# A change to a kernel

A Trainium2 kernel in raw Bass. Each change is traced through the code before it is run; then its result is given, and at the end why.

## The inputs

From the reference program:

~~~python
kernel_name = 'mk_gnn_preln_d1_gnn_r8_da88e5'
~~~

The reference program's inputs, by name, type and shape:

~~~text
x: float32 [12500, 128]
src: int32 [412500]
dst: int32 [412500]
edge_attr_64: float32 [412500, 64]
L0_gnn_Wn: float32 [128, 128]
L0_gnn_bn: float32 [128]
L0_gnn_Wq: float32 [128, 128]
L0_gnn_bq: float32 [128]
L0_gnn_Wk: float32 [128, 128]
L0_gnn_bk: float32 [128]
L0_gnn_Wv: float32 [128, 128]
L0_gnn_bv: float32 [128]
L0_gnn_We: float32 [64, 128]
L0_gnn_be: float32 [128]
L0_gnn_A1: float32 [384, 128]
L0_gnn_b1: float32 [128]
L0_gnn_A2: float32 [128, 8]
L0_gnn_b2: float32 [8]
L0_gnn_gamma: float32 [128]
L0_gnn_beta: float32 [128]
~~~

## The kernel

This version passes the check below. Parts that the changes do not touch are left out, as marked.

~~~python
from collections import namedtuple
from contextlib import ExitStack
import concourse.bass as bass
from concourse import mybir
P = 128
PER = 8
GE = P * PER
UNROLL = 4
COPIES = 4
HALF = PER // 2
WIN = 64
EPS = 1e-5
# ... lines 13 to 16 left out
UNIT = 4
# ... lines 18 to 22 left out
PAIR = 2 * UNITS
RING = 9
BITS = 3
BATCH = 3
# ... lines 27 to 39 left out
Scores = namedtuple("Scores", "h u_rows lo_b q_rows q_rest q_bits onehot low mid raised kept ps_lo ps_z ps_s ps_sum u_in q_in "
                              "lo_ready lo_spread one_ready z_ready low_ready mid_ready s_ready raised_ready kept_ready sum_made scored q_chain")
def run_steps(eng, first, loop_from, loop_to, last, step):
# ... lines 43 to 48 left out
    for s in range(loop_to + 1, last + 1):
        step(s, s % UNROLL)
def known(s):
    return isinstance(s, int)
def at_least(s, n):
    return (not known(s)) or s >= n
def count(s, u, unit, ahead=0):
    g, v = s + ahead, (u + ahead) % UNROLL
    if known(s):
        return unit * (g // UNROLL + 1)
    return (g - v) * (unit // UNROLL) + unit
def gnn_layer(nc, x, src, dst, edge, Wn, bn, Wq, bq, Wk, bk, Wv, bv, We, be, A1, b1, A2, b2,
# ... lines 61 to 63 left out
    H = A2.shape[1]
# ... lines 65 to 72 left out
    NT = TR + 1
    NPAD = NT * P
    NBK = NT + 1
# ... lines 76 to 81 left out
    assert E % GE and N % P and NT % 2 == 0 and PAIR // 2 == RING
# ... lines 83 to 87 left out
    def nodes_of(table, t, n):
        if known(t) and t == TR and table.shape[0] < NPAD:
# ... lines 90 to 92 left out
    with ExitStack() as ctx:
        def sb(name, shape, dt=F32):
            return ctx.enter_context(nc.sbuf_tensor(name, shape, dt))
        def sem(name):
            return ctx.enter_context(nc.semaphore(name))
# ... lines 98 to 117 left out
        a2_at = sb("a2_at", [P, BATCH, COLS])
        b2_at = sb("b2_at", [P, 1])
        same_edge = sb("same_edge", [P, BATCH * UNIT])
# ... lines 121 to 131 left out
        with ExitStack() as st:
# ... lines 133 to 202 left out
            def tiles(s):
                return 2 if known(s) and s == NSTEP else NB
            def upto_last(s):
                return (not known(s)) or 0 <= s <= NSTEP
            def node_steps(eng, step):
                run_steps(eng, -3, UNROLL + 1, LOOP_END, NSTEP, step)
            with nc.Block() as block:
                @block.gpsimd
                def _(pool):
# ... lines 212 to 226 left out
                    nc.gpsimd.memset(same_edge[:], 1.0).then_inc(made, 1)
# ... lines 228 to 238 left out
                    edge_of = same_edge[:].rearrange("p (r c) -> p r c", r=BATCH)
                    nc.gpsimd.affine_select(out=edge_of, in_=edge_of, compare_op=ALU.is_ge, fill=0.0,
                                            base=0, pattern=[[-H, BATCH], [-COLS, UNIT]], channel_multiplier=1).then_inc(made, 1)
                    pool.wait_ge(made, N_FILLED + 6)
                    nc.gpsimd.affine_select(out=edge_of, in_=edge_of, compare_op=ALU.is_ge, fill=0.0,
                                            base=H - 1, pattern=[[H, BATCH], [COLS, UNIT]], channel_multiplier=-1).then_inc(made, 1)
# ... lines 245 to 264 left out
                def _(sp):
                    row = lambda v: v.rearrange("(a d) -> a d", a=1).to_broadcast([P, v.shape[0]])
                    col = lambda v: v.rearrange("(d a) -> d a", a=1)
                    def load_x(s, u):
                        if known(s) and s == NSTEP:
# ... lines 270 to 295 left out
                    for c in range(UNIT):
                        for m in range(BATCH):
# ... lines 298 to 303 left out
                    def step(s, u):
# ... lines 305 to 307 left out
                        if known(s) and s < 0:
# ... lines 309 to 321 left out
                    sp.wait_ge(last_emptied, 16 * PIECES * -(-PART // TAIL) + 16 * UNIT * BATCH)
# ... lines 323 to 325 left out
                def _(pe):
# ... lines 327 to 340 left out
                    def turn(s, u):
# ... lines 342 to 344 left out
                        for k in range(tiles(s)):
                            last = pe.transpose(ps_t[:, u % 2, k * P:(k + 1) * P], xn[:, u % 2, k, :], ident[:])
                        last.then_inc(turned, 1)
                    def project(s, u):
                        pe.wait_ge(hT_ready, s + 1)
                        if known(s) and s == 0:
# ... lines 351 to 365 left out
                    for c in range(CH):
                        pe.matmul(ps_w[:, 0, c * P:(c + 1) * P], dmin[:, c:c + 1].to_broadcast([P, P]), ident[:],
                                  start=True, stop=True)
                        last = pe.matmul(ps_w[:, 1, c * P:(c + 1) * P], dspan[:, c:c + 1].to_broadcast([P, P]), ident[:],
                                         start=True, stop=True)
                    last.then_inc(span_turned, 1)
# ... lines 372 to 410 left out
                def _(dve):
# ... lines 412 to 455 left out
                    def weights_of():
# ... lines 457 to 467 left out
                        for m in range(BATCH):
# ... lines 469 to 478 left out
                    def step(s, u):
                        if known(s) and LOOP_END < s <= LOOP_END + 2 * CH:
# ... lines 481 to 483 left out
                        if known(s) and s == -1:
# ... lines 485 to 487 left out
                        if known(s) and s == -2:
# ... lines 489 to 503 left out
        def group_edges(s):
            return TAIL0 if known(s) and s == LAST else s * GE
        def in_group(s, n):
            return (not known(s)) or 0 <= s + n < NG
        def one_by_one(lo, hi, step):
            for s in range(lo, hi):
                step(s, s % UNROLL)
        def looped(eng, lo, hi, step):
            assert lo % UNROLL == 0 and (hi - lo) % UNROLL == 0
            with eng.Fori(0, (hi - lo) // UNROLL) as i:
                for k in range(UNROLL):
                    step(i * UNROLL + (lo + k), k)
        LOOPS_END = UNROLL * (LAST // UNROLL)
        def group_steps(eng, step):
            one_by_one(0, UNROLL, step)
            looped(eng, UNROLL, LOOPS_END, step)
            one_by_one(LOOPS_END, NG, step)
        NP = NT // 2
        PU = PAIR // 2
        HELD = NT * PART
        def has_pair(i, k):
            return (not known(i)) or 0 <= i * PU + k < NP * PU
        def past_pair(i, k):
            return (not known(i)) or i * PU + k >= 0
        def pair_at(i, k):
            return i + k // PU, k % PU
        def load_unit(sp, o, i, k):
            if not has_pair(i, k):
                return
            g = i * PU + k
            if past_pair(i, k - RING):
                sp.wait_ge(o.z_ready, g - (RING - 1))
                sp.sem_inc(passed, 1)
            sp.dma_start(o.u_rows[:, k % RING, :, :],
                         slots_tab[o.h][bass.ds(i * (2 * CAP) + k * (UNIT * P), UNIT * P), :].rearrange("(c p) f -> p c f", p=P)[:, :, D:D + U0]
                         ).then_inc(o.u_in[k % RING], 16)
            if k == 3:
                load_q(sp, o, i, 1)
            if k == 8 and has_pair(i, k + 1):
                load_q(sp, o, i + 1, 0)
        def load_q(sp, o, i, b):
            if past_pair(i, -PU):
# ... lines 546 to 551 stand in the diff
            if past_pair(i, k - n):
# ... lines 553 to 559 stand in the diff
            if past_pair(i, k - n):
                pe.wait_ge(o.mid_ready, g - (n - 1))
            for c in range(UNIT):
                pe.matmul(o.ps_z[:, k % n, c, :], o.u_rows[:, k % RING, c, 1:U0], ident[:], is_transpose=True,
                          start=(c == 0), stop=False, skip_group_check=True)
            if k == 0:
                pe.wait_ge(o.q_chain, i * 8 + 4)
            if k == 4:
                pe.wait_ge(o.q_chain, i * 8 + 8)
            pe.wait_ge(o.one_ready, g + 1)
            for b, c0, c1 in (((0, 0, UNIT),) if k < 4 else ((1, 0, UNIT),) if k > 4 else ((0, 0, 2), (1, 2, UNIT))):
                for m in range(BITS):
# ... lines 572 to 578 stand in the diff
                act.wait_ge(o.z_ready, i * PU - 4 + 4 * b)
                act.wait_ge(o.q_chain, i * 8 + 4 * b)
            elif b:
                act.wait_ge(o.q_chain, 4)
            nc.scalar.activation(o.q_bits[:, b, 0, :], o.q_rows[:, b, :], ACT.Copy).then_inc(o.q_chain, 1)
        def q_left(dve, o, i, b):
            dve.wait_ge(o.q_chain, i * 8 + (4 * b + 1))
            nc.vector.tensor_tensor(o.q_rest[:], o.q_rows[:, b, :], o.q_bits[:, b, 0, :], ALU.subtract).then_inc(o.q_chain, 1)
        def q_middle(act, o, i, b):
            act.wait_ge(o.q_chain, i * 8 + (4 * b + 2))
            nc.scalar.activation(o.q_bits[:, b, 1, :], o.q_rest[:], ACT.Copy).then_inc(o.q_chain, 1)
        def q_last(dve, o, i, b):
            dve.wait_ge(o.q_chain, i * 8 + (4 * b + 3))
            nc.vector.tensor_tensor(o.q_bits[:, b, 2, :], o.q_rest[:], o.q_bits[:, b, 1, :], ALU.subtract).then_inc(o.q_chain, 1)
        def q_on_act(act, o, i, k):
            if k == 0:
                q_top(act, o, i, 1)
            if k == 1:
                q_middle(act, o, i, 1)
            if k == 5 and has_pair(i, PU):
                q_top(act, o, i + 1, 0)
            if k == 6 and has_pair(i, PU):
                q_middle(act, o, i + 1, 0)
        def q_on_dve(dve, o, i, k):
            if k == 0:
                q_left(dve, o, i, 1)
            if k == 1:
                q_last(dve, o, i, 1)
            if k == 5 and has_pair(i, PU):
                q_left(dve, o, i + 1, 0)
            if k == 6 and has_pair(i, PU):
                q_last(dve, o, i + 1, 0)
        def batch_at(i, k):
            return i * (PU // BATCH) + k // BATCH
        def heads(pe, o, i, k):
            g, n, m = i * PU + k, o.mid.shape[1], k % BATCH
            pe.wait_ge(o.mid_ready, g + 1)
            if m == 0 and past_pair(i, k - BATCH):
                pe.wait_ge(o.raised_ready, batch_at(i, k))
            if k == 1 and o.ps_sum is o.ps_s and past_pair(i, -PU):
                pe.wait_ge(o.scored, i)
# ... lines 620 to 646 stand in the diff
            act.wait_ge(o.z_ready, g + 1)
            if past_pair(i, k - n):
                act.wait_ge(o.mid_ready, g - (n - 1))
            nc.scalar.activation(o.low[:, k % n, :, :], o.ps_z[:, k % o.ps_z.shape[1], :, :], ACT.Copy, scale=SLOPE
                                 ).then_inc(o.low_ready, 1)
        def local_ids(dve, o, i, k):
# ... lines 653 to 663 stand in the diff
                                    ).then_inc(o.one_ready, 1)
        def leaky_z(dve, o, i, k):
# ... lines 666 to 672 stand in the diff
            def tmp(name, shape, dt=F32):
                return st.enter_context(nc.sbuf_tensor(name, shape, dt))
            def psum(name, shape):
                return st.enter_context(nc.psum_tensor(name, shape, F32))
            src_c = tmp("src_c", [P, 2, SEG, PER], I32)
            dst_c = tmp("dst_c", [P, 2, SEG, PER], I32)
            lo_all = tmp("lo_all", [P, NG, PER], BF16)
            rel_all = tmp("rel_all", [P, NG, PER], BF16)
            bkt_all = tmp("bkt_all", [P, NG, PER], BF16)
            bkt_i = tmp("bkt_i", [P, SEG, PER], I32)
            edges = tmp("edges", [P, UNROLL, PER, P])
            mixed = tmp("mixed", [P, 2, PER, P])
            hot = tmp("hot", [P, 2, PER, NBK], BF16)
            twos = tmp("twos", [P, 2, HALF, NBK], BF16)
            held = tmp("held", [P, PER, NBK + PER])
            alike = tmp("alike", [P, PER, PER])
            base = tmp("base", [P, NBK])
            slot_f = tmp("slot_f", [P, UNROLL, PER])
            slot_i = tmp("slot_i", [P, UNROLL, PER], I32)
            rows = tmp("rows", [P, UNROLL, PER, RW])
            limit = tmp("limit", [P, PER])
# ... lines 694 to 699 left out
            o = Scores(h=0,
                       u_rows=tmp("u_rows0", [P, RING, UNIT, U0]), lo_b=tmp("lo_b0", [P, 3, UNIT], BF16),
# ... lines 702 to 704 left out
                       raised=tmp("raised0", [P, P]), kept=tmp("kept0", [P, P]),
                       ps_lo=psum("ps_lo0", [P, 1, UNIT, P]), ps_z=psum("ps_z0", [P, 1, UNIT, P]), ps_s=ps_s0, ps_sum=ps_s0,
                       u_in=[sem(f"u_in0_{r}") for r in range(RING)], q_in=[sem("q_in0_0"), sem("q_in0_1")],
                       lo_ready=sem("lo_ready0"), lo_spread=sem("lo_spread0"), one_ready=sem("one_ready0"), z_ready=sem("z_ready0"),
                       low_ready=sem("low_ready0"), mid_ready=sem("mid_ready0"), s_ready=sem("s_ready0"),
                       raised_ready=sem("raised_ready0"), kept_ready=sem("kept_ready0"), sum_made=sem("sum_made0"), scored=sem("scored0"), q_chain=sem("q_chain0"))
# ... lines 711 to 742 left out
            def both_steps(eng, step):
# ... lines 744 to 747 left out
                with eng.Fori(1, NP - 1) as i:
                    four(i)
                four(NP - 1)
            with nc.Block() as block:
                @block.sync
                def _(sp):
# ... lines 754 to 790 left out
                    def load_both(s, u, i, units):
                        load(s, u)
                        for k in units:
                            load_unit(sp, o, *pair_at(i, k + LEAD))
# ... lines 795 to 849 left out
                def _(pe):
                    def turn_half(s, u, b):
# ... lines 852 to 856 left out
                        for k in range(HALF):
                            last = pe.transpose(ps_e[:, k, :], edges[:, u, HALF * b + k, :], ident[:])
                        last.then_inc(half_turned, 1)
                    def rank(s, u):
# ... lines 861 to 863 left out
                        for j in range(HALF):
                            pe.matmul(ps_rank[:, 0:NBK], before_b[:], twos[:, u % 2, j, :], start=(j == 0), stop=False,
                                      skip_group_check=True)
                        for j in range(HALF):
                            last = pe.matmul(ps_rank[:, NBK:2 * NBK], ones_b[:], twos[:, u % 2, j, :], start=False,
                                             stop=(j == HALF - 1), skip_group_check=True)
                        last.then_inc(rank_made, 1)
                    def make_rows(s, u, k):
# ... lines 872 to 877 left out
                        for j in (2 * k, 2 * k + 1):
                            last = pe.matmul(ps_row[:, k % 2, j % 2, :], mixed[:, u % 2, j, :], win[:, u, :], start=True, stop=True)
                        last.then_inc(row_made, 1)
# ... lines 881 to 892 left out
                    def unit(i, k):
                        if past_pair(i, k - 1):
                            heads(pe, o, *pair_at(i, k - 1))
                        if has_pair(i, k + 1):
                            spread_lo(pe, o, *pair_at(i, k + 1))
                        if k % BATCH == 1 and past_pair(i, k - 4):
                            sum_heads(pe, o, *pair_at(i, k - 4))
                        make_z(pe, o, i, k)
# ... lines 901 to 923 left out
                    with pe.If(flag):
# ... lines 925 to 930 left out
                        spread_lo(pe, o, 0, 0)
                        both_steps(pe, both)
                        heads(pe, o, NP - 1, PU - 1)
                        sum_heads(pe, o, NP - 1, PU - 1)
                        one_by_one(BOTH + UNROLL * NP, NG, step)
                @block.scalar
                def _(act):
# ... lines 938 to 963 left out
                    def unit(i, k):
                        if k % BATCH == 0 and past_pair(i, k - 1):
                            raise_heads(act, o, *pair_at(i, k - 1))
# ... lines 967 to 989 left out
                    with act.If(flag):
# ... lines 991 to 999 left out
                        raise_heads(act, o, NP - 1, PU - 1)
                        one_by_one(BOTH + UNROLL * NP, NG, step)
                @block.vector
                def _(dve):
# ... lines 1004 to 1098 left out
                    def unit(i, k):
                        if has_pair(i, k + 1):
                            one_of(dve, o, *pair_at(i, k + 1))
                        leaky_z(dve, o, i, k)
                        if k % BATCH == 0 and past_pair(i, k - 1):
                            keep_heads(dve, o, *pair_at(i, k - 1))
                        if k == 1 and past_pair(i, -PU):
                            take_scores(dve, o, i - 1)
                        q_on_dve(dve, o, i, k)
                        if has_pair(i, k + 2):
                            local_ids(dve, o, *pair_at(i, k + 2))
# ... lines 1110 to 1119 left out
                    with dve.If(flag):
# ... lines 1121 to 1145 left out
                        local_ids(dve, o, 0, 0)
                        local_ids(dve, o, 0, 1)
                        one_of(dve, o, 0, 0)
# ... lines 1149 to 1151 left out
                        keep_heads(dve, o, NP - 1, PU - 1)
                        take_scores(dve, o, NP - 1)
                        one_by_one(BOTH + UNROLL * NP, NG, step)
# ... lines 1155 to 1174 left out
        def nine_steps(eng, step):
            for k in range(PU):
                step(0, k)
            with eng.Fori(1, NP - 1) as i:
                for k in range(PU):
                    step(i, k)
            for k in range(PU):
                step(NP - 1, k)
# ... lines 1183 to 1194 left out
        def has(i, k):
            return (not known(i)) or 0 <= i * PAIR + k < NU
        def past(i, k):
            return (not known(i)) or i * PAIR + k >= 0
# ... lines 1199 to 1211 left out
        with ExitStack() as st:
# ... lines 1213 to 1217 left out
            inside = tmp("inside", [P, NT * CHUNKS])
            top = tmp("top", [P, 1])
            top_all = tmp("top_all", [P, 1])
            shift = tmp("shift", [P, 1])
            total = tmp("total", [P, 1])
            total_all = tmp("total_all", [P, 1])
            inv = tmp("inv", [P, 1])
            VRING = 9
            v_rows = tmp("v_rows", [P, VRING, UNIT, U0])
            spot = tmp("spot", [P, 2, UNIT, P])
            apart = tmp("apart", [P, 2, P])
            minus = tmp("minus", [P, NT * CHUNKS])
            x_rows = tmp("x_rows", [P, 2, D])
            xb = tmp("xb", [P, 2, D])
            y_sb = tmp("y_sb", [P, D])
            y_stats = tmp("y_stats", [P, 6])
            y_mv = tmp("y_mv", [P, 2])
            y_std = tmp("y_std", [P, 1])
            y_rstd = tmp("y_rstd", [P, 1])
            y_g = tmp("y_g", [P, D])
            o_sb = tmp("o_sb", [P, 2, D])
# ... lines 1239 to 1244 stand in the diff
                           onehot=tmp("onehot", [P, 3, UNIT, P], BF16), low=tmp("low", [P, 3, UNIT, P]), mid=tmp("mid", [P, 3, UNIT, P]),
                           raised=tmp("raised", [P, P]), kept=tmp("kept", [P, P]),
# ... lines 1247 to 1255 stand in the diff
        top_spread = sem("top_spread")
        shifted = sem("shifted")
        exp_ready = sem("exp_ready")
        sum_spread = sem("sum_spread")
        divisor = sem("divisor")
        v_in = [sem(f"v_in{r}") for r in range(VRING)]
        xr_in = [sem("xr_in0"), sem("xr_in1")]
        spot_ready = sem("spot_ready")
        minus_ready = sem("minus_ready")
        apart_ready = sem("apart_ready")
        last_ready = sem("last_ready")
        y_made = sem("y_made")
        y_part = sem("y_part")
        y_chain = sem("y_chain")
        y_std_ready = sem("y_std_ready")
        xb_ready = sem("xb_ready")
        o_ready = sem("o_ready")
        o_out = [sem("o_out0"), sem("o_out1")]
        with ExitStack() as st:
            def tmp(name, shape, dt=F32):
                return st.enter_context(nc.sbuf_tensor(name, shape, dt))
# ... lines 1277 to 1323 left out
            with ExitStack() as ps2:
                sp_z = ps2.enter_context(nc.psum_tensor("sp_z", [P, 2, PER, P], F32))
                sp_e = ps2.enter_context(nc.psum_tensor("sp_e", [P, HALF, P], F32))
                sp_s = ps2.enter_context(nc.psum_tensor("sp_s", [P, 512], F32))
            with ExitStack() as ps2:
                sp_src = ps2.enter_context(nc.psum_tensor("sp_src", [P, PER, P], F32))
                sp_x = ps2.enter_context(nc.psum_tensor("sp_x", [P, PER, P], F32))
# ... lines 1331 to 1357 left out
        with nc.Block() as block:
            @block.sync
            def _(sp):
                def load_values(i, k):
# ... lines 1362 to 1373 left out
                    if k % UNITS == 0:
# ... lines 1375 to 1378 left out
                        if known(t) and t == TR:
# ... lines 1380 to 1423 left out
            def _(pool):
                def add_beta(i, k):
# ... lines 1426 to 1431 left out
                    n = NREM if known(t) and t == TR else P
# ... lines 1433 to 1474 left out
                    pool.wait_ge(f_in, 16 * (COPIES + 1) * (t + 1))
                    nc.gpsimd.tensor_tensor(sxb[0:n, :], sx[0:n, :], beta_b[0:n, :], ALU.add).then_inc(f_chain, 1)
                def with_gather():
                    nc.gpsimd.memset(zeros[:], 0.0).then_inc(sl_made, 1)
                    group_steps(pool, gather1)
                    pool.wait_ge(sl_scored, 3 * NG)
                    nc.gpsimd.memset(earlier[:], 1.0).then_inc(sl_made, 1)
                    pool.wait_ge(sl_made, 2)
                    nc.gpsimd.affine_select(out=earlier[:], in_=earlier[:], compare_op=ALU.is_gt, fill=0.0,
                                            base=0, pattern=[[-1, P]], channel_multiplier=1).then_inc(sl_made, 1)
                    pool.wait_ge(sl_sums, 1)
                    nc.gpsimd.partition_all_reduce(sl_top[:, 1:2], sl_top[:, 0:1], P, RMAX).then_inc(sl_sums, 1)
                    pool.wait_ge(sl_sums, 6)
                    nc.gpsimd.partition_all_reduce(sl_total[:, 1:2], sl_total[:, 0:1], P, RADD).then_inc(sl_sums, 1)
                    pool.wait_ge(sl_zeroed, 16 * COPIES * (ZROWS // P))
                    gather2(0, 0)
                    group_steps(pool, step2)
                    pool.wait_ge(added, 16 * PER * NG)
                    for t in range(NT):
                        beta3(t)
                branches(pool, with_slots, with_gather)
# ... lines 1496 to 1508 stand in the diff
                    g, b = i * PAIR + k, k // UNITS % 2
                    pe.wait_ge(spot_ready, g + 1)
                    pe.wait_ge(last_ready, g + 1)
                    if k % UNITS == 0 and past(i, k - PAIR):
                        pe.wait_ge(y_chain, i * 10 + (5 * b - 9))
                    for c in range(UNIT):
                        last = pe.matmul(ps_y[:, b, 0:D], spot[:, k % 2, c, :], v_rows[:, k % VRING, c, 0:D],
                                         start=(k % UNITS == 0 and c == 0), stop=(k % UNITS == UNITS - 1 and c == UNIT - 1),
# ... lines 1517 to 1527 stand in the diff
                    if at_least(s, 1):
                        pe.wait_ge(sl_edgeT, s)
                    for k in range(HALF):
                        last = pe.transpose(sp_e[:, k, :], sl_edges[:, u, 2 * k:2 * k + 2, :].rearrange("p j f -> p (j f)"), ident[:])
                    last.then_inc(sl_turned, 1)
                def z1(s, u):
                    pe.wait_ge(sl_edgeT, s + 1)
                    pe.wait_ge(g_in[u], count(s, u, 32 * PER))
                    if at_least(s, 2):
                        pe.wait_ge(sl_mid_ready, s * 2 - 2)
                    for b in range(2):
                        lo = DE * b
                        pe.matmul(sp_z[:, u % 2, HALF * b:HALF * (b + 1), :].rearrange("p k e -> p (k e)"), w2[lo:lo + DE, :],
                                  edgeT[lo:lo + DE, u % 2, :, :].rearrange("p k e -> p (k e)"),
                                  start=True, stop=False, skip_group_check=True)
                        for k in range(HALF):
                            pe.matmul(sp_z[:, u % 2, HALF * b + k, :], kv_rows[:, u, 2 * k + b, D:2 * D], ident[:],
                                      start=False, stop=False, skip_group_check=True)
                            last = pe.matmul(sp_z[:, u % 2, HALF * b + k, :], sl_q[:, u, 2 * k + b, :], ident[:],
                                             start=False, stop=(k == HALF - 1), skip_group_check=True)
                        last.then_inc(sl_z, 1)
                def heads1(s, u):
# ... lines 1550 to 1552 left out
                    for b in range(2):
                        for k in range(HALF):
                            j = 2 * k + b
                            last = pe.matmul(sp_s[:, j * H:(j + 1) * H], sl_mid[:, u % 2, HALF * b + k, :], a2[:], start=True, stop=True)
                    last.then_inc(sl_s, 1)
# ... lines 1558 to 1562 left out
                def spread_src(s, u):
                    pe.wait_ge(src_float, s + 1)
                    for b in range(2):
                        if at_least(s, 1):
                            pe.wait_ge(counted, s * 2 - (1 - b))
                        for j in range(HALF * b, HALF * (b + 1)):
                            last = pe.matmul(sp_src[:, j, :], src_f[:, u, j:j + 1].to_broadcast([P, P]), ident[:], start=True, stop=True)
                        last.then_inc(src_spread, 1)
                def combine(s, u):
                    for b in range(2):
                        pe.wait_ge(same_ready, s * 2 + (b + 1))
                        pe.wait_ge(weighed, s * 2 + (b + 1))
                        if at_least(s, 1):
                            pe.wait_ge(x_copied, s * 2 - (1 - b))
                        for j in range(HALF * b, HALF * (b + 1)):
                            last = pe.matmul(sp_x[:, j, :], same[:, u % 2, j, :], w_rows[:, u % 2, j, :], start=True, stop=True)
                        last.then_inc(x_made, 1)
                def step2(s, u):
                    if in_group(s, 1):
                        spread_src(s + 1, (u + 1) % UNROLL)
                    combine(s, u)
                def with_gather():
                    turn1(0, 0)
                    group_steps(pe, step1)
                    spread_src(0, 0)
                    group_steps(pe, step2)
                branches(pe, with_slots, with_gather)
            @block.scalar
            def _(act):
# ... lines 1592 to 1599 stand in the diff
                    t = i * 2 + (k // UNITS - 1)
                    act.wait_ge(y_chain, t * 5 + 3)
                    nc.scalar.activation(y_std[:], y_mv[:, 1:2], ACT.Sqrt, bias=eps[:, 0:1]).then_inc(y_std_ready, 1)
                def store(i, k):
                    if k % UNITS != UNITS - 1 or not past(i, k - UNITS):
                        return
                    t, b = i * 2 + (k // UNITS - 1), (k // UNITS - 1) % 2
                    act.wait_ge(o_ready, t + 1)
                    act.dma_start(out[bass.ds(t * P, P), :], o_sb[:, b, :]).then_inc(o_out[b], 16)
                def place_last(i, k):
                    g, c = i * PAIR + k, UNIT - 1
                    act.wait_ge(v_in[k % VRING], ring_count(i, k, VRING))
                    nc.scalar.activation(apart[:, k % 2, :], iota_f[:], ACT.Abs, scale=-1.0,
                                         bias=v_rows[:, k % VRING, c, D:D + 1]).then_inc(apart_ready, 1)
                    if past(i, k - 2):
                        act.wait_ge(y_part, g - 1)
                    act.wait_ge(apart_ready, g + 1)
                    nc.scalar.activation(spot[:, k % 2, c, :], apart[:, k % 2, :], ACT.Relu,
                                         scale=minus[:, bass.ds(column(i, k, c), 1)],
                                         bias=weight[:, bass.ds(column(i, k, c), 1)]).then_inc(last_ready, 1)
                def sum_step(i, k):
# ... lines 1621 to 1625 left out
                def with_slots():
                    q_top(act, o, 0, 0)
                    q_middle(act, o, 0, 0)
                    nine_steps(act, score_step)
                    raise_heads(act, o, NP - 1, PU - 1)
# ... lines 1631 to 1691 left out
                    copy_sums(s, u)
                def store3(t):
                    n = P if t < TR else NREM
                    act.wait_ge(f_chain, 10 * t + 6)
                    nc.scalar.activation(s_std[0:n, 0:1], s_mv[0:n, 1:2], ACT.Sqrt, bias=eps[0:n, 0:1]).then_inc(f_chain, 1)
                    act.wait_ge(f_chain, 10 * t + 10)
                    act.dma_start(out[t * P:t * P + n, :], so[0:n, :]).then_inc(f_out, 16)
                def with_gather():
                    copy_edges(0, 0)
                    group_steps(act, step1)
                    act.wait_ge(sl_sums, 2)
                    nc.scalar.mul(sl_shift[:], sl_top[:, 1:2], -1.0 / H).then_inc(sl_sums, 1)
                    act.wait_ge(sl_sums, 3)
                    nc.scalar.activation(sl_weight[:], sl_score[:], ACT.Exp, bias=sl_shift[:, 0:1], scale=1.0 / H).then_inc(sl_sums, 1)
                    act.wait_ge(sl_sums, 6)
                    prepare2(0, 0)
                    group_steps(act, step2)
                    for t in range(NT):
                        store3(t)
                    act.wait_ge(f_out, 16 * NT)
                branches(act, with_slots, with_gather)
# ... lines 1713 to 1727 stand in the diff
                    for h in range(PIECES):
                        op = nc.vector.tensor_tensor(inside[:, h * HELD:(h + 1) * HELD].rearrange("p (t c) -> p t c", c=PART),
                                                     slot_of[:].rearrange("p (a c) -> p a c", a=1).to_broadcast([P, NT, PART]),
                                                     cnt[:, 0:NT, h].rearrange("p (t a) -> p t a", a=1).to_broadcast([P, NT, PART]),
                                                     ALU.is_lt)
                    op.then_inc(mask_chain, 1)
                    dve.wait_ge(mask_chain, 1)
                    nc.vector.tensor_scalar(weight[:], inside[:], 3e38, -3e38, ALU.mult, ALU.add).then_inc(mask_chain, 1)
                    dve.wait_ge(mask_chain, 2)
                    nc.vector.tensor_tensor(score[:], score[:], weight[:], ALU.add).then_inc(mask_chain, 1)
                    dve.wait_ge(mask_chain, 3)
                    nc.vector.tensor_reduce(top[:], score[:], AX_X, ALU.max).then_inc(mask_chain, 1)
                def place(i, k):
                    g = i * PAIR + k
                    dve.wait_ge(v_in[k % VRING], ring_count(i, k, VRING))
                    if past(i, k - 2):
                        dve.wait_ge(y_part, g - 1)
                    for c in range(UNIT - 1):
                        op = nc.vector.tensor_scalar(spot[:, k % 2, c, :], iota_f[:], v_rows[:, k % VRING, c, D:D + 1],
                                                     weight[:, bass.ds(column(i, k, c), 1)], ALU.is_equal, ALU.mult)
                    op.then_inc(spot_ready, 1)
                def finish(i, k, part_of):
# ... lines 1750 to 1763 left out
                        dve.wait_ge(y_chain, t * 5 + 3)
                        nc.vector.scalar_tensor_tensor(y_g[:], y_sb[:], y_mv[:, 0:1], gamma_b[:], ALU.subtract, ALU.mult
                                                       ).then_inc(y_chain, 1)
                    elif part_of == 5:
                        dve.wait_ge(y_std_ready, t + 1)
                        nc.vector.reciprocal(y_rstd[:], y_std[:]).then_inc(y_chain, 1)
                    elif part_of == 6:
                        dve.wait_ge(y_chain, t * 5 + 5)
                        dve.wait_ge(xb_ready, t + 1)
                        if (not known(t)) or t >= 2:
                            dve.wait_ge(o_out[b], (t - b) * 8)
                        nc.vector.scalar_tensor_tensor(o_sb[:, b, :], y_g[:], y_rstd[:, 0:1], xb[:, b, :], ALU.mult, ALU.add
                                                       ).then_inc(o_ready, 1)
                def sum_step(i, k):
                    if has(i, k + 1):
                        place(*unit_at(i, k + 1))
                    if has(i, k) and past(i, k - UNITS):
                        if 1 <= k % UNITS <= 6:
                            finish(i, k, k % UNITS)
                def with_slots():
                    for k in range(3):
# ... lines 1785 to 1790 stand in the diff
                    keep_heads(dve, o, NP - 1, PU - 1)
                    take_scores(dve, o, NP - 1)
                    mask_scores()
                    dve.wait_ge(sum_spread, 1)
                    nc.vector.reciprocal(inv[:], total_all[:]).then_inc(divisor, 1)
                    dve.wait_ge(divisor, 1)
                    place(0, 0)
                    unit_steps(dve, sum_step)
                    for part_of in range(1, 7):
                        finish(NT // 2, part_of, part_of)
                def leaky1(s, u):
                    if at_least(s, 2):
                        dve.wait_ge(sl_s, s - 1)
                    for b in range(2):
                        dve.wait_ge(sl_low_ready, s * 2 + (b + 1))
                        h0, h1 = HALF * b, HALF * (b + 1)
                        nc.vector.tensor_tensor(sl_mid[:, u % 2, h0:h1, :], sl_low[:, u % 2, h0:h1, :], sp_z[:, u % 2, h0:h1, :],
                                                ALU.max).then_inc(sl_mid_ready, 1)
                def head_sum1(s, u):
                    dve.wait_ge(sl_s, s + 1)
                    nc.vector.tensor_tensor(sl_head[:], sp_s[:, 0:PER * H].rearrange("p (j h) -> p j h", j=PER), b2_rep[:, 0:PER, :],
# ... lines 1812 to 1903 left out
~~~

## The check

Each version is built for the chip and then run in the instruction-level simulator with its race detector on. The run must end, and the outputs must be finite and agree with the reference within bounds. A version can fail by a data race, a semaphore race, a deadlock, NaN or inf, wrong values, a read of memory that it has not written, or a refusal by the build. The simulator fills memory that was never written with NaN and refuses most reads of bytes that still belong to an earlier tile. The race detector takes semaphore waits and drains, with what follows from them, as order. Queue order serves between TensorE's matmuls and transposes, except in the row-tile case below; on another engine it does not order a compute instruction's write after an earlier compute instruction's read, whatever the distance. It also counts as data races, when nothing orders them, two engines on one PSUM bank and 32-partition quadrant, reads included; two matmuls from different row tiles of one tiling mode into one bank and quadrant; and two Pool instructions in which different Q7 cores both read or both write the same 16 partitions, the cores being counted from each operand's start partition. A wait on an engine's compute instruction covers its earlier compute instructions. Most reads of SBUF or PSUM bytes last written under another tensor's name are refused, padding included.

## Change 1, to the kernel above

~~~diff
--- before.py
+++ after.py
@@ -546,6 +546,16 @@
                 sp.wait_ge(o.q_chain, i * 8 + (4 * b - 6))
                 sp.sem_inc(passed, 1)
             sp.dma_start(o.q_rows[:, b, :], q_tab[bass.ds(i * (2 * P) + b * P, P), :]).then_inc(o.q_in[b], 16)
+        def spread_count(o, i, k):
+            g = i * PU + k
+            if o.h == 0:
+                return g + 1
+            return 1 if known(i) and g < 3 else g - 1
+        def heads_count(o, i, k):
+            return i * PU + k + (1 if o.h == 0 else 3)
+        def sum_count(o, i, k):
+            n = i * (PU // BATCH) + k // BATCH
+            return n + 1 if o.h == 0 else n * BATCH + 8
         def spread_lo(pe, o, i, k):
             g, n = i * PU + k, o.ps_lo.shape[1]
             pe.wait_ge(o.lo_ready, g + 1)
@@ -553,7 +563,9 @@
                 pe.wait_ge(o.one_ready, g - (n - 1))
             for c in range(UNIT):
                 last = pe.matmul(o.ps_lo[:, k % n, c, :], o.lo_b[:, k % 3, c:c + 1].to_broadcast([P, P]), ident_b[:], start=True, stop=True)
-            last.then_inc(o.lo_spread, 1)
+            if o.h == 0:
+                last.then_inc(o.lo_spread, 1)
+            return last
         def make_z(pe, o, i, k):
             g, n = i * PU + k, o.ps_z.shape[1]
             pe.wait_ge(o.u_in[k % RING], i * 16 + 16)
@@ -572,7 +584,9 @@
                     last = pe.matmul(o.ps_z[:, k % n, c0:c1, :].rearrange("p c e -> p (c e)"), o.q_bits[:, b, m, :],
                                      o.onehot[:, k % 3, c0:c1, :].rearrange("p c e -> p (c e)"), start=False,
                                      stop=(c1 == UNIT and m == BITS - 1), skip_group_check=True)
-            last.then_inc(o.z_ready, 1)
+            if o.h == 0:
+                last.then_inc(o.z_ready, 1)
+            return last
         def q_top(act, o, i, b):
             act.wait_ge(o.q_in[b], i * 16 + 16)
             if past_pair(i, -PU):
@@ -620,27 +634,31 @@
             for c in range(UNIT):
                 last = pe.matmul(o.ps_s[c * COLS:(c + 1) * COLS, 0:P], a2_at[:, m, :], o.mid[:, k % n, c, :],
                                  start=(m == 0), stop=(m == BATCH - 1), skip_group_check=True)
-            last.then_inc(o.s_ready, 1)
+            if o.h == 0:
+                last.then_inc(o.s_ready, 1)
+            return last
         def sum_heads(pe, o, i, k):
             at, w = k // BATCH * BATCH * UNIT, BATCH * UNIT
             own = o.ps_sum is not o.ps_s
             pe.wait_ge(o.kept_ready, batch_at(i, k) + 1)
             if own and k // BATCH == 0 and past_pair(i, -PU):
                 pe.wait_ge(o.scored, i)
-            pe.matmul(o.ps_sum[:, P + at:P + at + w], o.kept[:], same_edge[:], start=own, stop=True, skip_group_check=True
-                      ).then_inc(o.sum_made, 1)
+            last = pe.matmul(o.ps_sum[:, P + at:P + at + w], o.kept[:], same_edge[:], start=own, stop=True, skip_group_check=True)
+            if o.h == 0:
+                last.then_inc(o.sum_made, 1)
+            return last
         def raise_heads(act, o, i, k):
-            act.wait_ge(o.s_ready, i * PU + k // BATCH * BATCH + BATCH)
+            act.wait_ge(o.s_ready, heads_count(o, i, k // BATCH * BATCH + BATCH - 1))
             if past_pair(i, k - BATCH):
                 act.wait_ge(o.kept_ready, batch_at(i, k))
             nc.scalar.activation(o.raised[:], o.ps_s[:, 0:P], ACT.Identity, bias=b2_at[:, 0:1]).then_inc(o.raised_ready, 1)
         def keep_heads(dve, o, i, k):
             dve.wait_ge(o.raised_ready, batch_at(i, k) + 1)
             if past_pair(i, k - BATCH):
-                dve.wait_ge(o.sum_made, batch_at(i, k))
+                dve.wait_ge(o.sum_made, sum_count(o, i, k - BATCH))
             nc.vector.scalar_tensor_tensor(o.kept[:], o.raised[:], SLOPE, o.raised[:], ALU.mult, ALU.max).then_inc(o.kept_ready, 1)
         def take_scores(dve, o, i):
-            dve.wait_ge(o.sum_made, i * (PU // BATCH) + PU // BATCH)
+            dve.wait_ge(o.sum_made, sum_count(o, i, PU - 1))
             nc.vector.tensor_copy(score[:, bass.ds(i * CHUNKS + o.h * HELD, CHUNKS)], o.ps_sum[:, P:P + CHUNKS]).then_inc(o.scored, 1)
         def scale_z(act, o, i, k):
             g, n = i * PU + k, o.low.shape[1]
@@ -653,11 +671,11 @@
             g = i * PU + k
             dve.wait_ge(o.u_in[k % RING], i * 16 + 16)
             if past_pair(i, k - 3):
-                dve.wait_ge(o.lo_spread, g - 2)
+                dve.wait_ge(o.lo_spread, spread_count(o, i, k - 3))
             nc.vector.tensor_copy(o.lo_b[:, k % 3, :], o.u_rows[:, k % RING, :, 0]).then_inc(o.lo_ready, 1)
         def one_of(dve, o, i, k):
             g = i * PU + k
-            dve.wait_ge(o.lo_spread, g + 1)
+            dve.wait_ge(o.lo_spread, spread_count(o, i, k))
             if past_pair(i, k - 3):
                 dve.wait_ge(o.z_ready, g - 2)
             nc.vector.tensor_scalar(o.onehot[:, k % 3, :, :], o.ps_lo[:, k % o.ps_lo.shape[1], :, :], part[:, 0:1], None, ALU.is_equal
@@ -666,7 +684,7 @@
             g, n = i * PU + k, o.mid.shape[1]
             dve.wait_ge(o.low_ready, g + 1)
             if past_pair(i, k - n):
-                dve.wait_ge(o.s_ready, g - (n - 1))
+                dve.wait_ge(o.s_ready, heads_count(o, i, k - n))
             nc.vector.tensor_tensor(o.mid[:, k % n, :, :], o.low[:, k % o.low.shape[1], :, :], o.ps_z[:, k % o.ps_z.shape[1], :, :], ALU.max
                                     ).then_inc(o.mid_ready, 1)
         with ExitStack() as st:
@@ -1239,6 +1257,7 @@
             with ExitStack() as ps1:
                 def psum1(name, shape):
                     return ps1.enter_context(nc.psum_tensor(name, shape, F32))
+                stepped = sem("stepped")
                 o = Scores(h=1,
                            u_rows=tmp("u_rows", [P, RING, UNIT, U0]), lo_b=tmp("lo_b", [P, 3, UNIT], BF16), q_rows=tmp("q_rows", [P, 2, D]),
                            q_rest=tmp("q_rest", [P, D]), q_bits=tmp("q_bits", [P, 2, BITS, D], BF16),
@@ -1247,9 +1266,9 @@
                            ps_lo=psum1("ps_lo", [P, 3, UNIT, P]), ps_z=psum1("ps_z", [P, 3, UNIT, P]), ps_s=psum1("ps_s", [P, 512]),
                            ps_sum=psum1("ps_sum", [P, 512]),
                            u_in=[sem(f"u_in{r}") for r in range(RING)], q_in=[sem("q_in0"), sem("q_in1")],
-                           lo_ready=sem("lo_ready"), lo_spread=sem("lo_spread"), one_ready=sem("one_ready"), z_ready=sem("z_ready"),
-                           low_ready=sem("low_ready"), mid_ready=sem("mid_ready"), s_ready=sem("s_ready"),
-                           raised_ready=sem("raised_ready"), kept_ready=sem("kept_ready"), sum_made=sem("sum_made"), scored=sem("scored"), q_chain=sem("q_chain"))
+                           lo_ready=sem("lo_ready"), lo_spread=stepped, one_ready=sem("one_ready"), z_ready=stepped,
+                           low_ready=sem("low_ready"), mid_ready=sem("mid_ready"), s_ready=stepped,
+                           raised_ready=sem("raised_ready"), kept_ready=sem("kept_ready"), sum_made=stepped, scored=sem("scored"), q_chain=sem("q_chain"))
             with ExitStack() as ps1:
                 ps_y = ps1.enter_context(nc.psum_tensor("ps_y", [P, 2, 512], F32))
         mask_chain = sem("mask_chain")
@@ -1496,13 +1515,15 @@
             @block.tensor
             def _(pe):
                 def score_step(i, k):
-                    if has_pair(i, k + 2):
-                        spread_lo(pe, o, *pair_at(i, k + 2))
+                    if has_pair(i, k + 3):
+                        spread_lo(pe, o, *pair_at(i, k + 3))
                     if has_pair(i, k + 1):
-                        make_z(pe, o, *pair_at(i, k + 1))
-                    if k % BATCH == 2 and past_pair(i, k - 5):
-                        sum_heads(pe, o, *pair_at(i, k - 5))
-                    heads(pe, o, i, k)
+                        last = make_z(pe, o, *pair_at(i, k + 1))
+                    if k % BATCH == 0 and past_pair(i, k - 2 * BATCH):
+                        sum_heads(pe, o, *pair_at(i, k - 2 * BATCH))
+                    if past_pair(i, k - 1):
+                        last = heads(pe, o, *pair_at(i, k - 1))
+                    last.then_inc(stepped, 1)
                 def sum_step(i, k):
                     if not has(i, k):
                         return
@@ -1517,11 +1538,12 @@
                                          skip_group_check=True)
                     last.then_inc(y_part, 1)
                 def with_slots():
-                    spread_lo(pe, o, 0, 0)
-                    spread_lo(pe, o, 0, 1)
-                    make_z(pe, o, 0, 0)
+                    for k in range(3):
+                        spread_lo(pe, o, 0, k)
+                    make_z(pe, o, 0, 0).then_inc(stepped, 1)
                     nine_steps(pe, score_step)
-                    sum_heads(pe, o, NP - 1, PU - 1)
+                    score_step(NP, 0)
+                    sum_heads(pe, o, NP - 1, PU - 1).then_inc(stepped, BATCH)
                     unit_steps(pe, sum_step)
                 def turn1(s, u):
                     pe.wait_ge(s_in[u], count(s, u, 48))
@@ -1592,8 +1614,8 @@
                 def score_step(i, k):
                     scale_z(act, o, i, k)
                     q_on_act(act, o, i, k)
-                    if k % BATCH == 0 and past_pair(i, k - 1):
-                        raise_heads(act, o, *pair_at(i, k - 1))
+                    if k % BATCH == 1 and past_pair(i, k - 2):
+                        raise_heads(act, o, *pair_at(i, k - 2))
                 def root(i, k):
                     if k % UNITS != 4 or not past(i, k - UNITS):
                         return
@@ -1713,15 +1735,15 @@
             @block.vector
             def _(dve):
                 def score_step(i, k):
+                    if has_pair(i, k + 2):
+                        one_of(dve, o, *pair_at(i, k + 2))
                     leaky_z(dve, o, i, k)
                     q_on_dve(dve, o, i, k)
-                    if k % BATCH == 1 and past_pair(i, k - 2):
-                        keep_heads(dve, o, *pair_at(i, k - 2))
-                    if has_pair(i, k + 2):
-                        one_of(dve, o, *pair_at(i, k + 2))
-                    if has_pair(i, k + 3):
-                        local_ids(dve, o, *pair_at(i, k + 3))
-                    if k == 4 and past_pair(i, -PU):
+                    if k % BATCH == 2 and past_pair(i, k - 3):
+                        keep_heads(dve, o, *pair_at(i, k - 3))
+                    if has_pair(i, k + 4):
+                        local_ids(dve, o, *pair_at(i, k + 4))
+                    if k == 5 and past_pair(i, -PU):
                         take_scores(dve, o, i - 1)
                 def mask_scores():
                     dve.wait_ge(o.scored, NP)
@@ -1785,6 +1807,8 @@
                         local_ids(dve, o, 0, k)
                     for k in range(2):
                         one_of(dve, o, 0, k)
+                        if k == 0:
+                            local_ids(dve, o, 0, 3)
                     q_left(dve, o, 0, 0)
                     q_last(dve, o, 0, 0)
                     nine_steps(dve, score_step)
~~~

### Trace

1. The hunks in order.
   - New `spread_count`, `heads_count` and `sum_count`: wait values for h == 0 and h == 1.
   - `spread_lo`, `make_z`, `heads`, `sum_heads`: increment only for `o.h == 0` and return `last`.
   - `raise_heads`, `keep_heads`, `take_scores`, `local_ids`, `one_of`, `leaky_z`: waits go through the new counts.
   - h == 1 `Scores`: `lo_spread`, `z_ready`, `s_ready` and `sum_made` all become one semaphore, `stepped`.
   - PE `score_step`: spreads three ahead, heads one behind, sum six behind, one increment per step.
   - PE `with_slots`: three spreads, then `make_z(...).then_inc(stepped, 1)`, the steps, an extra `score_step(NP, 0)`, and a last sum that adds BATCH.
   - ACT `score_step`: raises at k % 3 == 1.
   - DVE `score_step`: `one_of` goes first, keep at k % 3 == 2, `local_ids` four ahead, scores taken at k == 5.
   - DVE `with_slots`: `local_ids(0, 3)` is placed after `one_of(0, 0)`.

2. Do the h == 0 counts change? With PU = 9, `spread_count(o, i, k - 3)` is g - 2, `heads_count` for raising is 9i + 3(k//3) + 3, `sum_count(o, i, k - 3)` is `batch_at`, and `sum_count(o, i, 8)` is 3i + 3. These equal the removed expressions, and the increments remain for `o.h == 0`. The `h == 0` part is unaffected.

3. What does `stepped` hold in steady state for h == 1? The first `make_z` gives 1, and step g brings it to g + 2.
   - Spread g is issued in step g - 3, giving g - 1, as `spread_count` says for g >= 3.
   - z of unit g is issued in step g - 1, giving g + 1, which the unchanged z waits use.
   - Heads of unit g is in step g + 1, giving g + 3.
   - The sum of batch n is in step 3n + 6, giving 3n + 8.
   - At the end, `score_step(NP, 0)` gives 9NP + 2, and the last sum adds 3 for 9NP + 5; `sum_count` for batch 3NP - 1 is 9NP - 3 + 8 = 9NP + 5.

   In step 0, `past_pair(0, -1)` is false, so `last` comes from `make_z(0, 1)` and is defined. The numbers agree.

4. Can one increment stand for several matmul groups? The Trainium skill's TensorE page states that matmuls start and complete in program order, so the last matmul of a step covers the earlier ones. Only PE increments `stepped`, so no two engines' increments can be confused in a wait.

5. Does a middle trip close a circle? Take PE step g.
   - It waits for `local_ids(g + 3)`, `one_of(g + 1)` and `leaky_z(g - 1)`, all in DVE step g - 1 or earlier.
   - The sum at g = 3n + 6 needs the keep from DVE step 3n + 5.
   - Heads of unit g - 1 = 3n needs the raise from ACT step 3n + 1 = g. That raise waits for `stepped` g + 1, which is PE step g - 1.
   - DVE step g waits at most on PE step g - 1, through `one_of(g + 2)` with count g + 1.
   - `take_scores` at 9i + 5 waits for 9i + 5, which PE step 9i + 3 gives; the sum that waits on `scored` i is in PE step 9i + 6.

   The middle trip makes progress.

6. Are the rings safe there? `one_of(g + 2)` overwrites the onehot slot of unit g - 1 after z(g - 1). `local_ids(g + 4)` overwrites the `lo_b` slot of g + 1 after spread g + 1. `spread_lo(g + 3)` overwrites the `ps_lo` slot of g after `one_ready` g + 1. A `ps_lo` slot is 4 x 128 x 4 = 2048 bytes, one bank; three plus three for `ps_z` plus two makes eight banks. No race shows.

7. The first trip, with `stepped` = 0. On DVE, `local_ids(0, 0)` to `local_ids(0, 2)` have no `past_pair(i, k - 3)` wait, so `lo_ready` reaches 3. On PE, `spread_lo(0, 0)` to `(0, 2)` wait for `lo_ready` 1, 2, 3 and have no `one_ready` wait, so they run. In them, `if o.h == 0: last.then_inc(o.lo_spread, 1)` does nothing for h == 1, and `with_slots` ignores the returned matmul. `stepped` stays 0.

8. What does PE do next? `make_z(pe, o, 0, 0).then_inc(stepped, 1)` is the first increment. Inside it, PE issues the `u_rows` transposes, waits `o.q_chain` 4, and then `pe.wait_ge(o.one_ready, g + 1)` with g = 0, hence 1. The matmul that carries the increment comes after that wait.

9. Who raises `one_ready` to 1? DVE's `one_of(dve, o, 0, 0)`, whose first line is `dve.wait_ge(o.lo_spread, spread_count(o, i, k))`. With `known(0)` and g = 0 < 3 the count is 1, and `o.lo_spread` is `stepped`. So `one_of(0, 0)` waits for `stepped` >= 1, which only the end of `make_z(0, 0)` gives, and `make_z(0, 0)` waits for `one_ready` >= 1, which only `one_of(0, 0)` gives.

10. Can another line break the circle? `stepped` is created by this diff, and the diff's other increments are in PE `score_step` and after the loop, both later on the blocked queue. `one_ready` for this `o` is raised in `one_of` only. DVE is also stuck before `q_left(dve, o, 0, 0)`, so `q_chain` stops at 1 and PE blocks even sooner, at `q_chain` 4. Before the change each spread had its own increment of `lo_spread`, which released `one_of`. The circle holds on every schedule of the slot path. The flag that selects that path is in lines left out; `with_slots` is the path that the kernel is built around.

11. Weighing: the steady-state counts, the ring reuse and the final counts all hold, so no race or wrong value is met earlier. The start-up circle between `one_of(0, 0)` and `make_z(0, 0)` is certain, since no increment of `stepped` follows the first spreads. The forecast is that the run stops in the `h == 1` scoring with PE and DVE waiting on each other.

Verdict before the run: it deadlocks (chance of passing: 3 in 100).

### Result

The version deadlocked.

~~~text
DeadlockException: Deadlock detected!
simulate(): machine quiescent with 14 timeline(s) still parked — deadlock:
  Core 0: DVE waits for PE, PE waits for ACT, ACT waits for DVE.
  The program has branches, so an instruction said to be still to come may never run.
  Core 0: DVE is stuck at I-17018 (TensorScalarPtr, kernel.py:681): stepped (Sem189) is 0 and must be >= 1. PE I-13465 (Matmult, kernel.py:584) would add 1, but comes 3 instructions after I-13462, where PE is stuck; 29 more instructions would add to it.
  Core 0: PE is stuck at I-13462 (EventSemaphore, just before kernel.py:584): q_chain (Sem208) is 1 and must be >= 4. ACT I-15321 (Activation, kernel.py:603) would add 1, but ACT is stuck at it; 
~~~

## Trying a fix

Steps 9 and 10 found it: DVE waits in `one_of(0, 0)` for `stepped` 1, holding `q_chain` at 1 where PE needs 4. The first three spreads need their own signal, because `local_ids(0, 3)`, ahead of `q_left`, closes the same circle.

~~~diff
--- before.py
+++ after.py
@@ -552,4 +552,7 @@
                 return g + 1
             return 1 if known(i) and g < 3 else g - 1
+        def wait_spread(dve, o, i, k):
+            early = known(i) and i * PU + k < 3
+            dve.wait_ge(o.lo_spread if o.h == 0 or early else o.z_ready, spread_count(o, i, k))
         def heads_count(o, i, k):
             return i * PU + k + (1 if o.h == 0 else 3)
@@ -672,9 +675,9 @@
             dve.wait_ge(o.u_in[k % RING], i * 16 + 16)
             if past_pair(i, k - 3):
-                dve.wait_ge(o.lo_spread, spread_count(o, i, k - 3))
+                wait_spread(dve, o, i, k - 3)
             nc.vector.tensor_copy(o.lo_b[:, k % 3, :], o.u_rows[:, k % RING, :, 0]).then_inc(o.lo_ready, 1)
         def one_of(dve, o, i, k):
             g = i * PU + k
-            dve.wait_ge(o.lo_spread, spread_count(o, i, k))
+            wait_spread(dve, o, i, k)
             if past_pair(i, k - 3):
                 dve.wait_ge(o.z_ready, g - 2)
@@ -1267,5 +1270,5 @@
                            ps_sum=psum1("ps_sum", [P, 512]),
                            u_in=[sem(f"u_in{r}") for r in range(RING)], q_in=[sem("q_in0"), sem("q_in1")],
-                           lo_ready=sem("lo_ready"), lo_spread=stepped, one_ready=sem("one_ready"), z_ready=stepped,
+                           lo_ready=sem("lo_ready"), lo_spread=sem("lo_spread"), one_ready=sem("one_ready"), z_ready=stepped,
                            low_ready=sem("low_ready"), mid_ready=sem("mid_ready"), s_ready=stepped,
                            raised_ready=sem("raised_ready"), kept_ready=sem("kept_ready"), sum_made=stepped, scored=sem("scored"), q_chain=sem("q_chain"))
@@ -1540,5 +1543,6 @@
                 def with_slots():
                     for k in range(3):
-                        spread_lo(pe, o, 0, k)
+                        last = spread_lo(pe, o, 0, k)
+                    last.then_inc(o.lo_spread, 1)
                     make_z(pe, o, 0, 0).then_inc(stepped, 1)
                     nine_steps(pe, score_step)
~~~

The third spread now raises `lo_spread` to 1 before `make_z(0, 0)`. DVE can finish `one_of(0, 0)`, `local_ids(0, 3)`, `one_of(0, 1)` and the q parts, so `q_chain` reaches 4. Spreads from unit 3 keep count g - 1 on `stepped`, so the other counts stand. One semaphore comes back where the change removed three on balance. The remaining risk is a fault in the later trips or in left-out lines that the deadlock hid. Chance of passing: 87 in 100.

The patched version passed the check.

The pass confirms that a signal given after the third spread lets the run start and end, with the other `stepped` counts unchanged; it was not run on a chip. The patch cures the fault. It gives up a small part of the merge, since `lo_spread` is a semaphore of its own again, with one increment. Moving the wait of `local_ids(0, 3)` to it was not tested alone; the code supports it.

## Why change 1 failed

The deciding rule is in the code: a wait needs an increment that does not itself depend on that wait. The Trainium skill's hang page names unsatisfiable semaphore waits as a usual cause of hangs, so a chip would hang too (not run). Before the change, the increments of the first two spreads, given ahead of any z work, protected these lines.

The trace in hindsight. Steps 7 to 10 decided it and hold; step 10 also foresaw that PE stops at the `q_chain` wait, ahead of the `one_ready` wait of step 8. Recounting steps 3, 5 and 6 gives the same values, for example `take_scores` at 9i + 5 and a final `stepped` of 9NP + 5. The patched version keeps those counts and the step schedule, and its pass bears them out, which the failing run could not, as it stopped before them. Step 10 left open the branch flag, whose lines are left out; the message shows that the slot path was taken.

To carry over. When several semaphores are merged into one increment per step, check the prologue separately: each first wait needs enough increments that do not depend on that wait, even if the steady-state counts agree. On an in-order queue such an increment stands ahead of every instruction that depends on the wait.
